# A change to a kernel

A Trainium2 kernel in Tile. Each change is traced through the code before it is run; then its result is given, and at the end why.

## The inputs

From the reference program:

~~~python
kernel_name = 'mk_gps_d1_gnn_r16_5ec06f'
~~~

The reference program's inputs, by name, type and shape:

~~~text
x: float32 [625, 768]
src: int32 [20625]
dst: int32 [20625]
edge_weight1: float32 [20625, 1]
L0_gnn_W_ah: float32 [768, 768]
L0_gnn_b_ah: float32 [768]
L0_gnn_W0: float32 [768, 768]
L0_gnn_a_src0: float32 [4, 192]
L0_gnn_a_dst0: float32 [4, 192]
L0_gnn_b0: float32 [768]
L0_gnn_W1: float32 [768, 768]
L0_gnn_a_src1: float32 [4, 192]
L0_gnn_a_dst1: float32 [4, 192]
L0_gnn_b1: float32 [768]
L0_gnn_W2: float32 [768, 768]
L0_gnn_a_src2: float32 [4, 192]
L0_gnn_a_dst2: float32 [4, 192]
L0_gnn_b2: float32 [768]
L0_gnn_W_out: float32 [2304, 768]
L0_gnn_b_out: float32 [768]
L0_mix_w_qkv: float32 [768, 2304]
L0_mix_w_proj: float32 [768, 768]
L0_mix_b_proj: float32 [768]
L0_ffn_W1_w: float32 [768, 2304]
L0_ffn_W1_b: float32 [2304]
L0_ffn_W2_w: float32 [768, 768]
L0_ffn_W2_b: float32 [768]
L0_ffn_r_w: float32 [768, 8]
L0_ffn_r_b: float32 [8]
L0_ffn_fc_w: float32 [8, 768, 3072]
L0_ffn_fc_b: float32 [8, 3072]
L0_ffn_proj_w: float32 [8, 3072, 768]
L0_ffn_proj_b: float32 [8, 768]
L0_ffn_ln1_w: float32 [768]
L0_ffn_ln1_b: float32 [768]
L0_ffn_ln2_w: float32 [768]
L0_ffn_ln2_b: float32 [768]
~~~

## The kernel

This version passes the check below. Parts that the changes do not touch are left out, as marked.

~~~python
from contextlib import ExitStack
import concourse.bass as bass
import concourse.tile as tile
from concourse import mybir
from concourse.masks import make_identity
from concourse._compat import with_exitstack
F32 = mybir.dt.float32
F16 = mybir.dt.float16
BF16 = mybir.dt.bfloat16
I32 = mybir.dt.int32
U32 = mybir.dt.uint32
AF = mybir.ActivationFunctionType
OP = mybir.AluOpType
AX = mybir.AxisListType
PSUM = bass.MemoryType.PSUM
DRAM = bass.MemoryType.DRAM
N = 625
D = 768
P = 128
TP = 125
NT = N // TP
NC = D // P
HALF = D // 2
NL = 3
GH = 4
GC = D // GH
NEXP = 8
FF = 4 * D
NF = FF // P
NH2 = 313
BANK = 512
EDGES = 20625
NEG = -1e30
@with_exitstack
def kernel_body(ctx: ExitStack, tc: tile.TileContext, a: dict, out: bass.AP):
    nc = tc.nc
    const = ctx.enter_context(tc.tile_pool(name="const", bufs=1))
    xpool = ctx.enter_context(tc.tile_pool(name="xpool", bufs=1))
    fms = ExitStack()
    small = ctx.enter_context(tc.tile_pool(name="small", bufs=4))
    dram = ctx.enter_context(tc.tile_pool(name="dram", bufs=1, space=DRAM))
    fm = fms.enter_context(tc.tile_pool(name="fm", bufs=1))
    wpool = fms.enter_context(tc.tile_pool(name="wpool", bufs=3))
    def big(name, home):
        return fm.tile([P, NC, N], F32, tag=f"big{home}", name=name)
# ... lines 46 to 56 left out
    def move_rows(engine, dst, src):
        engine.dma_start(dst[0:112], src[0:112])
        engine.dma_start(dst[112:TP], src[112:TP])
    def bcast_row(pool, vec, name):
        n = vec.shape[-1]
        t = pool.tile([P, n], F32, tag=name, name=name)
        nc.gpsimd.dma_start(t, vec.partition_broadcast(P))
        return t
# ... lines 65 to 70 left out
        ve = small.tile([TP, 1], F32, tag="ve", name=f"ve_{name}")
        nc.vector.tensor_scalar_add(ve, mv[:, 1:2], 1e-5)
        rs = small.tile([TP, 1], F32, tag="rs", name=f"rs_{name}")
        nc.gpsimd.tensor_tensor(rs, ve, mhalf[0:TP, 0:1], OP.pow)
        return mv, rs
    ident = const.tile([P, P], F32, name="ident")
    make_identity(nc, ident)
    mhalf = const.tile([P, NC], F32, name="mhalf")
    nc.vector.memset(mhalf, -0.5)
    esb = ExitStack()
    adj = esb.enter_context(tc.tile_pool(name="adj", bufs=1))
    AT = adj.tile([TP, NT, N], F32, name="AT")
    pse_ = ExitStack()
    psb = pse_.enter_context(tc.tile_pool(name="psb", bufs=4, space=PSUM))
    psm = pse_.enter_context(tc.tile_pool(name="psm", bufs=2, space=PSUM))
    def b1(name):
        return psb.tile([P, BANK], F32, tag="b1", name=name)
    def mm(name):
        return psm.tile([P, 2 * BANK], F32, tag="mm", name=name)
    def blocks(ps):
        return ps[:, 0:NT * P].rearrange("p (t n) -> p t n", t=NT)[:, :, 0:TP]
    es = ExitStack()
    apool = es.enter_context(tc.tile_pool(name="apool", bufs=1, reuse_waits="tile"))
    maskb = apool.tile([TP, NT, N], BF16, name="maskb")
    ohp = es.enter_context(tc.tile_pool(name="ohp", bufs=6, reuse_waits="tile"))
    mxp = es.enter_context(tc.tile_pool(name="mxp", bufs=1, reuse_waits="tile"))
    tc.mark_branch_hint_location("far", "LikelyTaken", engines=[
        mybir.EngineType.PE, mybir.EngineType.DVE, mybir.EngineType.Activation, mybir.EngineType.Pool, mybir.EngineType.SP])
    NJ = EDGES // TP
    NJ3 = NJ // 3
    SPREAD = 20
    idx_i = []
    loads = ExitStack()
    loads.enter_context(tc.manual_schedule(engines={mybir.EngineType.SP, mybir.EngineType.Activation}))
    for s, (name, eng) in enumerate((("src", nc.scalar), ("dst", nc.sync))):
        idx_i.append(mxp.tile([TP, N], I32, tag="row", name=f"{name}_i", bufs=3)[0:NJ3, 0:3 * TP])
        eng.dma_start(idx_i[s], a[name].rearrange("(q e) -> q e", q=NJ3))
    xs = xpool.tile([TP, NT, D], F32, name="xs")
    def load_x(t):
        move_rows(nc.scalar if t == 1 else nc.sync, xs[:, t, :], a["x"][t * TP:(t + 1) * TP, :])
# ... lines 111 to 118 left out
    brow0 = apool.tile([NC, P], F32, name="brow0")
    nc.scalar.dma_start(brow0, a["L0_gnn_b_ah"].rearrange("(c p) -> c p", p=P))
    loads.close()
    brow = apool.tile([60 - NC, P], F32, name="brow")
    def load_brow():
        r0 = 0
        for nm in ("L0_gnn_b0", "L0_gnn_b1", "L0_gnn_b2", "L0_ffn_W1_b", "L0_ffn_W2_b",
                   "L0_ffn_ln1_w", "L0_ffn_ln1_b", "L0_ffn_ln2_w", "L0_ffn_ln2_b"):
            v = a[nm] if nm != "L0_ffn_W1_b" else a[nm][2 * D:3 * D]
            nc.sync.dma_start(brow[r0:r0 + NC, :], v.rearrange("(c p) -> c p", p=P))
            r0 += NC
    iota = apool.tile([TP, N + 1], F16, name="iota")
    nc.gpsimd.iota(iota, pattern=[[1, N + 1]], base=0, channel_multiplier=0,
                   allow_small_or_imprecise_dtypes=True)
    far = apool.tile([TP, NJ], F32, name="far")
    nc.gpsimd.iota(far, pattern=[[1, NJ]], base=0, channel_multiplier=0,
                   allow_small_or_imprecise_dtypes=True)
    odd = mxp.tile([TP, N], F32, tag="qk", name="odd", bufs=3)[0:NJ3, 0:3 * TP]
    nc.gpsimd.iota(odd.rearrange("q (r e) -> q r e", r=3), pattern=[[2, 3], [0, TP]], base=1, channel_multiplier=6,
                   allow_small_or_imprecise_dtypes=True)
    A = apool.tile([TP, NT, N], F32, name="A")
    ones_col = const.tile([P, 1], F32, name="ones_col")
    nc.vector.memset(ones_col, 1.0)
    fetch = const.tile([P, 1], F32, name="fetch")
    nc.scalar.copy(fetch, ones_col)
    for b in range(NT):
        (nc.vector if b < 3 else nc.gpsimd).memset(A[:, b, :], 0.0)
# ... lines 146 to 156 stand in the diff
        xn = ohp.tile([P, D], F32, tag="xn", name=f"xn{t}", bufs=XB)[0:TP]
        nc.vector.tensor_scalar(xn, xs[:, t, :], mv[:, 0:1], rs, op0=OP.subtract, op1=OP.mult)
        return xn
    front = ExitStack()
    front.enter_context(tc.manual_schedule(engines={mybir.EngineType.PE, mybir.EngineType.Pool}))
    with tc.manual_schedule(engines={mybir.EngineType.DVE}):
        rf = [mxp.tile([P, N], F32, tag="kk", name=f"rf{s}", bufs=2)[0:NJ3, 0:3 * TP] for s in range(2)]
        nc.vector.scalar_tensor_tensor(odd, odd, -0.5 * PER, idx_i[1], op0=OP.mult, op1=OP.add)
        nc.vector.scalar_tensor_tensor(odd, odd, -1.0, odd, op0=OP.mult, op1=OP.max)
        far_s = small.tile([NJ3, 1], F32, tag="fs", name="far_s")
        nc.vector.tensor_reduce(far_s, odd, AX.X, OP.max)
        nc.vector.tensor_scalar(far_s, far_s, float(SPREAD), None, op0=OP.is_gt)
        ps = b1("psfar")
        nc.tensor.matmul(ps[0:1, 0:1], far_s, ones_col[0:NJ3], start=True, stop=True)
        missed = apool.tile([1, 1], I32, name="missed")
# ... lines 172 to 174 left out
        ps = []
        for s in range(2):
            ps.append(b1(f"ps_{s}"))
            for r in range(3):
                nc.tensor.transpose(ps[s][0:TP, r * NJ3:(r + 1) * NJ3], rf[s][:, r * TP:(r + 1) * TP], ident[0:NJ3, 0:NJ3])
        st = [row_stats(xs[:, t, :], f"x{t}") for t in range(2)]
        xn = [norm_rows(0, st[0])]
        for s, f in enumerate((src_f, dst_f)):
            nc.vector.tensor_copy(f.rearrange("p (q r) -> p r q", r=3), ps[s][0:TP, 0:NJ].rearrange("p (r q) -> p r q", r=3))
        xn.append(norm_rows(1, st[1]))
        nc.vector.scalar_tensor_tensor(far, far, -PER, dst_f, op0=OP.mult, op1=OP.add)
        nc.vector.tensor_scalar(far, far, -0.5 * PER, None, op0=OP.add)
        nc.vector.scalar_tensor_tensor(far, far, -1.0, far, op0=OP.mult, op1=OP.max)
# ... lines 188 to 195 stand in the diff
    def by_signs(j):
        return j > 5 and j % 3 > 0
    def sources(j):
        os_ = ohp.tile([TP, ST], F16, tag="os", name=f"os{j}")
        if by_signs(j):
            nc.scalar.activation(os_, iota, AF.Sign, bias=src_b[:, j:j + 1])
# ... lines 202 to 221 stand in the diff
            od_ = ohp.tile([TP, ST], F16, tag="os", name="od_far")[:, 0:N]
            nc.vector.tensor_scalar(od_, iota[:, 0:N], far[:, bass.ds(i, 1)], None, op0=OP.is_equal)
            for b in range(NT):
                ps = mm(f"far{b}")
                for lo, hi in ((0, BANK), (BANK, N)):
                    nc.tensor.matmul(ps[0:TP, lo:hi], od_[:, b * TP:(b + 1) * TP], os_[:, lo:hi], start=True, stop=True)
                nc.vector.tensor_add(A[:, b, :], A[:, b, :], ps[0:TP, 0:N])
    ab = {}
    def load_vectors(l):
        for s, nm in enumerate(("a_src", "a_dst")):
            ab[l, s] = apool.tile([P, D], F32, tag=f"ab{s}", name=f"ab{l}{s}", bufs=1)
            nc.gpsimd.dma_start(ab[l, s], a[f"L0_gnn_{nm}{l}"].rearrange("h c -> (h c)").partition_broadcast(P))
    bcol = const.tile([P, 60], F32, name="bcol")
    B_AH, B_G, B_V, B_W2, LN1W, LN1B, LN2W, LN2B = 0, 6, 24, 30, 36, 42, 48, 54
    b_proj = bcast_row(apool, a["L0_mix_b_proj"], "b_proj")
    AHEAD = 7
# ... lines 238 to 264 stand in the diff
            pt = b1(f"ptx{t}_{c0}").rearrange("p (c n) -> p c n", c=4)
            for c in range(c0, c1):
                nc.tensor.transpose(pt[:, c - c0, 0:TP], xn[:, c * P:(c + 1) * P], ident[0:TP, 0:TP])
            nc.scalar.copy(xnT[:, c0:c1, t * TP:(t + 1) * TP], pt[:, 0:c1 - c0, 0:TP])
    wa = const.tile([P, NC, 2 * NL * GH], F32, name="wa")
    wal = {}
    def load_fold(n):
        if n >= NL * NC:
            return
        l, k = divmod(n, NC)
        if k == 0:
            load_vectors(l)
        wal[n] = ohp.tile([P, D], F32, tag="wal", name=f"wal{n}", bufs=3)
        nc.sync.dma_start(wal[n], a[f"L0_gnn_W{l}"][k * P:(k + 1) * P, :])
    def fold_vectors(n):
        load_fold(n + 2)
        l, k = divmod(n, NC)
        for s in range(2):
            for h in range(GH):
                jk = ohp.tile([P, GC], F32, tag="jk", name=f"jk{n}{s}{h}", bufs=2)
                col = s * NL * GH + l * GH + h
                nc.vector.tensor_tensor_reduce(
                    jk, wal[n][:, h * GC:(h + 1) * GC], ab[l, s][:, h * GC:(h + 1) * GC],
                    1.0, 0.0, OP.mult, OP.add, wa[:, k, col:col + 1])
    HV = ((0, NH2), (NH2, N))
    def half_product(name, w, c0, hv, halves=HV):
        ps = b1(name)
        lo, hi = halves[hv]
        for k in range(NC):
            nc.tensor.matmul(ps[:, 0:hi - lo], w[:, k, c0:c0 + P], xnT[:, k, lo:hi],
                             start=(k == 0), stop=(k == NC - 1))
        return ps[:, 0:hi - lo]
    x1T = big("x1T", 1)
    def x1_slice(c, hv):
        g, cc = divmod(c, 3)
        halves = ((0, 2 * TP), (2 * TP, N))
        ps = half_product(f"psx1_{c}{hv}", wah[g], cc * P, hv, halves)
# ... lines 302 to 310 left out
    tq4 = (home[:, 9:11], apool.tile([P, 1, NH2], F32, name="tq4"))
# ... lines 312 to 315 left out
    def load_pair(n):
# ... lines 317 to 319 left out
        w4 = wt[:, 0:2 * D].rearrange("p (r k c) -> p r k c", r=2, k=NC)
        for r, (s, c) in enumerate(pair_chunks(n)):
            nc.sync.dma_start(w4[:, r], wq[:, :, s, c * P:(c + 1) * P])
        more = wt[:, 2 * D:3 * D].rearrange("p (i k c) -> p i k c", i=2, k=3)
        A = {(r, h): w4[:, r, 3 * h:3 * h + 3, :] for r in range(2) for h in range(2)}
        mix[n] = dict(A=A, S={1: A[1, 0], 2: more[:, 0], 3: more[:, 1]})
    def pair_sum(n, i):
        if n >= len(PAIRS):
            return
        A, S = mix[n]["A"], mix[n]["S"]
        if i == 0:
            nc.vector.tensor_add(S[3], A[0, 0], A[1, 0])
        elif i == 1:
            nc.vector.tensor_add(S[1], A[1, 0], A[1, 1])
        elif i == 2:
            nc.vector.tensor_add(S[2], S[1], A[0, 0])
        else:
            t = ohp.tile([P, D], F32, tag="xn", name=f"s4p5_{n}", bufs=XB)
            S[4] = t[:, 0:HALF].rearrange("p (k c) -> p k c", k=3)
            mix[n]["p5"] = t[:, HALF:HALF + NH2]
            nc.vector.tensor_add(S[4], S[2], A[0, 1])
    def pair_step(n, i, j):
        q = mix[n]
        A, S = q["A"], q["S"]
        if i == 0:
            load_pair(n + 2)
            t = ohp.tile([P, D], F32, tag="xn", name=f"p1u_{n}", bufs=XB)
            q["p1"], q["u"] = t[:, 0:NH2], t[:, HALF:HALF + NH2]
            q["X"], q["Y"] = (b1(f"{nm}_q{n}")[:, 0:NH2] for nm in ("X", "Y"))
            if n % 3 < 2:
                q["to"] = [mxp.tile([P, N], F32, tag="qk", name=f"qk{n}_{s}", bufs=3) for s in range(2)]
            else:
                q["to"] = [yT[:, c, :] for s, c in pair_chunks(n)]
        if i == 3:
            q["Z"] = b1(f"Z_q{n}")[:, 0:NH2]
        to = q["to"]
        bank, st, mv, dst, first = (
            ("X", A[0, 0], xq[0, 0], q["p1"], True), ("Y", S[3], tq[3], to[1][:, NH2:N], True),
            ("X", S[2], tq[2], q["u"], False), ("Z", A[0, 1], xq[1, 0], to[0][:, 0:NH2], True),
            ("X", S[1], tq[1], q["p5"], False), ("Y", A[1, 1], None, to[1][:, 0:NH2], False),
            ("X", S[4], xq[1, 1], to[0][:, NH2:N], False))[i]
        ps = q[bank]
        for k in range(3):
            m = mv[:, k, :] if mv is not None else tq4[k // 2][:, k % 2, :]
            nc.tensor.matmul(ps, st[:, k, :], m, start=(first and k == 0), stop=(k == 2), skip_group_check=True)
        nc.scalar.copy(dst, ps[:, NH2 - (dst.shape[-1]):NH2])
# ... lines 366 to 368 left out
        if i == 3:
            later(j + AHEAD, lambda: nc.vector.tensor_add(to[0][:, 0:NH2], to[0][:, 0:NH2], q["p1"]))
        if i == 4:
            later(j + AHEAD, lambda: nc.vector.tensor_sub(to[1][:, NH2:N], to[1][:, NH2:N], q["p5"][:, 1:NH2]))
        if i == 5:
            later(j + AHEAD, lambda: nc.vector.tensor_sub(to[1][:, 0:NH2], to[1][:, 0:NH2], q["u"]))
        if i < 6:
            return
        if n % 3 == 2:
            for r, (s, c) in enumerate(pair_chunks(n)):
                later(j + AHEAD + r, lambda r=r, c=c: nc.vector.tensor_mul(to[r], to[r], mix["kk", c]))
            return
        c = pair_chunks(n)[0][1]
        sx = small.tile([P, 2, 2], F32, tag="sx", name=f"sx{c}")
        rn = small.tile([P, 2], F32, tag="rn", name=f"rn{c}")
        sn = small.tile([P, 2], F32, tag="sn", name=f"sn{c}")
        di = small.tile([P, 1], F32, tag="di", name=f"di{c}")
        cq = small.tile([P, 1], F32, tag="cq", name=f"cq{c}")
        def sums():
            for s in range(2):
                for m, f in ((1, AF.Copy), (0, AF.Square)):
                    jq = mxp.tile([P, N], BF16, tag="jq", name=f"jq{c}_{s}{m}", bufs=1)
                    nc.scalar.activation(jq, to[s], f, accum_out=sx[:, m, s:s + 1])
        def norms():
            kk = mix["kk", c] = mxp.tile([P, N], F32, tag="kk", name=f"kk{c}", bufs=2)
            nc.gpsimd.tensor_tensor(rn, sx[:, 0, :], mhalf[:, 0:2], OP.pow)
            nc.scalar.activation(kk, to[1], AF.Square, scale=rn[:, 1:2])
        def factor():
            kk = mix["kk", c]
            nc.vector.tensor_mul(sn, sx[:, 1, :], rn)
            nc.vector.tensor_scalar(di, sn[:, 0:1], sn[:, 1:2], float(N), op0=OP.mult, op1=OP.add)
            nc.vector.reciprocal(di, di)
            nc.vector.tensor_mul(cq, rn[:, 0:1], di)
            nc.vector.scalar_tensor_tensor(kk, to[0], cq, kk, op0=OP.mult, op1=OP.mult)
        later(j + AHEAD, sums)
        later(j + AHEAD + 3, norms)
        later(j + AHEAD + 6, factor)
# ... lines 406 to 410 left out
    asT = apool.tile([2 * NH, N], F32, name="asT")
    def terms(hv):
        lo, hi = HV[hv]
        ps = b1(f"psas{hv}")
        for k in range(NC):
            nc.tensor.matmul(ps[0:2 * NH, 0:hi - lo], wa[:, k, :], x1T[:, k, lo:hi], start=(k == 0), stop=(k == NC - 1))
        nc.scalar.copy(asT[:, lo:hi], ps[0:2 * NH, 0:hi - lo])
    def node_terms():
        nc.gpsimd.dma_start(row_d, asT)
        ps = b1("psad")
        for t in range(NT):
            nc.tensor.transpose(ps[0:TP, t * 2 * NH:(t + 1) * 2 * NH], asT[:, t * TP:(t + 1) * TP],
                                ident[0:2 * NH, 0:2 * NH])
        nc.scalar.copy(asd.rearrange("p t h -> p (t h)"), ps[0:TP, 0:NT * 2 * NH])
        nc.scalar.mul(as02, asd[:, :, 0:NH], 0.2)
    def head_row(p, half):
        row = mxp.tile([TP, N], F32, tag="row", name=f"row{p}_{half}", bufs=3)
        nc.gpsimd.dma_start(row, row_d[p].partition_broadcast(TP))
        return row
    def head_max(p, row, blks):
        for i in blks:
            jk = mxp.tile([TP, N], BF16, tag="jm", name=f"jm{p}_{i}", bufs=1)
            nc.vector.tensor_tensor_reduce(jk, row, maskb[:, i, :], 1.0, -3e38, OP.add, OP.max, mx[:, i, p:p + 1])
    work = [(2, lambda j, c=c, hv=hv: x1_slice(c, hv)) for hv in range(2) for c in range(NC)]
    work += [(len(steps), lambda j, n=n, steps=steps: [pair_step(n, i, j) for i in steps])
             for n in range(len(PAIRS)) for steps in ((0, 1), (2, 3), (4, 5, 6))]
    total = sum(w for w, fn in work)
    work = iter(work)
    def row_sums(i):
        if i == 0:
            nc.vector.tensor_sub(tq[1], xq[0, 0], xq[0, 1])
        elif i == 1:
            nc.vector.scalar_tensor_tensor(tq[2], tq[1], -1.0, xq[1, 1], op0=OP.mult, op1=OP.subtract)
# ... lines 444 to 454 left out
    def tile_work(j):
# ... lines 456 to 464 left out
            piece(j)
            n_done += size
        if j == 3:
            load_pair(0)
        if j in (14, 18, 22, 26):
            row_sums((j - 14) // 4)
        if j in (28, 29, 30, 31):
            pair_sum(0, j - 28)
        if j == 33:
            load_pair(1)
        if j in sums_at:
            pair_sum(*sums_at.pop(j))
        if 10 <= j < 10 + 4 * NL * NC and j % 4 == 2:
            fold_vectors((j - 10) // 4)
        if j in (84, 87):
            terms((j - 84) // 3)
        if j == 90:
            node_terms()
        if 92 <= j < 92 + 4 * NT and j % 4 == 0:
            t = (j - 92) // 4
            nc.vector.tensor_add(xs[:, t, :], xs[:, t, :], b_proj[0:TP])
        if j >= 97 and (j - 97) % 4 == 0 and p0 < NH:
            head_max(p0, rowt.pop(p0), range(2))
            p0 += 1
        if j >= 91 and len(rowt) < 3 and p0 + len(rowt) < NH:
            p = p0 + len(rowt)
            rowt[p] = head_row(p, 0)
    with tc.manual_schedule(engines={mybir.EngineType.DVE}):
        pb = b1("pb0")
        nc.tensor.transpose(pb[:, 0:NC], brow0, ident[0:NC, 0:NC])
        nc.scalar.copy(bcol[:, 0:NC], pb[:, 0:NC])
        for t in range(2):
            first_rows(t, xn[t])
        load_ah(1)
# ... lines 499 to 501 left out
        first_rows(2, xn[2])
# ... lines 503 to 506 left out
        pb = b1("pb")
        nc.tensor.transpose(pb[:, 0:60 - NC], brow, ident[0:60 - NC, 0:60 - NC])
        nc.scalar.copy(bcol[:, NC:], pb[:, 0:60 - NC])
    front.close()
    with tc.manual_schedule(engines={mybir.EngineType.DVE, mybir.EngineType.PE}):
        for j in range(6, NJ):
            tile_work(j)
        run_due(NJ + 100)
        wproj = {0: load_w(rows(a["L0_mix_w_proj"], 0, HALF), "wproj0")}
        pspr = {}
        def project(g, t):
            ps = pspr[g, t] = b1(f"pspr{g}_{t}")
            for k in range(NC):
# ... lines 520 to 525 stand in the diff
        nc.vector.tensor_sub(t1, b11, b12)
        nc.vector.scalar_tensor_tensor(t2, t1, -1.0, b22, op0=OP.mult, op1=OP.subtract)
        nc.vector.tensor_sub(t3, b12, b22)
        nc.vector.tensor_add(t4, t2, b21)
    def column_sums(wp, t):
        b_side(wp[0][:, 0:3], wp[1][:, 0:3], wp[0][:, 3:6], wp[1][:, 3:6], *(t[:, i] for i in range(4)))
    def node_sums(src, sv):
        a11, a21, a12, a22 = (src[:, 3 * j:3 * j + 3, 2 * TP * i:2 * TP * (i + 1)] for j in range(2) for i in range(2))
        nc.vector.tensor_add(sv[:, 0], a21, a22)
        nc.vector.tensor_add(sv[:, 1], sv[:, 0], a11)
        nc.vector.tensor_add(sv[:, 2], a11, a21)
# ... lines 537 to 541 left out
    gp = gat.enter_context(tc.tile_pool(name="gp", bufs=1, reuse_waits="tile"))
    adn = asd[:, :, NH:2 * NH]
    nc.vector.tensor_add(mx, mx, adn)
    nc.vector.scalar_tensor_tensor(mx, mx, 0.2, mx, op0=OP.mult, op1=OP.max)
    r12 = const.tile([TP, NT, 2, NH], F32, name="r12")
    for t in range(NT):
        nc.vector.tensor_sub(r12[:, t, 0, :], adn[:, t, :], mx[:, t, :])
        nc.vector.scalar_tensor_tensor(r12[:, t, 1, :], adn[:, t, :], 0.2, mx[:, t, :],
                                       op0=OP.mult, op1=OP.subtract)
    hs, nodeT = {}, {}
    h_homes = list(range(15))
    def plain_block(ps, t, src, w, first=True, last=True):
        for k in range(NC):
            nc.tensor.matmul(ps[0:TP, 0:HALF], src[:, k, t * TP:(t + 1) * TP], w[:, k, :],
                             start=(first and k == 0), stop=(last and k == NC - 1))
    def h_tile(u, t):
        home = h_homes.pop(0)
        h = gp.tile([TP, 2, GC + 1], F32, tag=f"h{home}", name=f"h{u}_{t}")
        nc.gpsimd.memset(h[:, :, GC:GC + 1], 1.0)
        hs[u, t] = (h, home)
        return h[:, :, 0:GC]
    def layer_h(l):
# ... lines 564 to 570 left out
        def product(ps, st, mv, first):
            for k in range(3):
                nc.tensor.matmul(ps, st(k), mv(k), start=(first and k == 0), stop=(k == 2), skip_group_check=True)
# ... lines 574 to 581 left out
        def left():
            b_side(w[0][:, 0:3], w[1][:, 0:3], w[0][:, 3:6], w[1][:, 3:6], *ts)
            for i in range(2):
                al.append(b1(f"alh{l}{i}")[0:TP, 0:HALF])
                product(al[i], of_x(0, 0, i), of_w(0, 0), True)
                p1.append(gp.tile([TP, HALF], F32, tag="p1", name=f"p1h{l}{i}", bufs=2))
                nc.scalar.copy(p1[i], al[i])
            for i in range(2):
                product(al[i], of_x(0, 1, i), of_w(1, 0), False)
                nc.scalar.copy(h_tile(2 * l, i), two(al[i]))
        def last():
            for g in range(2):
                ps = b1(f"psh{l}{g}")
                plain_block(ps, NT - 1, x1T, w[g])
                nc.scalar.copy(h_tile(2 * l + g, NT - 1), two(ps[0:TP, 0:HALF]))
        def rest(i):
            be, ga, de = (b1(f"{nm}h{l}{i}")[0:TP, 0:HALF] for nm in ("be", "ga", "de"))
# ... lines 599 to 610 left out
        return left, last, lambda: list(rest(0)), lambda: list(rest(1)), rest
    def head_steps(p, pts):
        rb = gp.tile([TP, 2, N], F32, tag="rb", name=f"rb{p}", bufs=2)
        nc.gpsimd.dma_start(rb, rT_d[:, p, :].partition_broadcast(TP))
        def first(t):
            u1 = gp.tile([TP, N], F32, tag="u1", name=f"u{p}_{t}", bufs=2)
            nc.scalar.activation(u1, rb[:, 0, :], AF.Identity, bias=asd[:, t, p:p + 1])
            return u1
        u1 = first(0)
        for t in range(NT):
            pt = gp.tile([TP, N], F32, tag="pt", name=f"pt{p}_{t}", bufs=10)
            nc.vector.scalar_tensor_tensor(pt, rb[:, 1, :], as02[:, t, p:p + 1], u1, op0=OP.add, op1=OP.max)
            if t + 1 < NT:
                u1 = first(t + 1)
            nc.scalar.activation(pt, pt, AF.Exp)
            nc.vector.scalar_tensor_tensor(pt, pt, 1.0, AT[:, t, :], op0=OP.min, op1=OP.mult)
            pts.append(pt)
# ... lines 628 to 632 left out
    def head_agg(p, pts, node):
        u, hd = divmod(p, 2)
        for i in range(NT):
            ps = b1(f"psg{p}_{i}")
            for s in range(NT):
                nc.tensor.matmul(ps[0:TP, 0:GC + 1], pts[s][:, i * TP:(i + 1) * TP], hs[u, s][0][:, hd, :],
                                 start=(s == 0), stop=(s == NT - 1))
            den = small.tile([TP, 1], F32, tag="den", name=f"den{p}_{i}")
            nc.vector.tensor_scalar_add(den, ps[0:TP, GC:GC + 1], 1e-16)
            nc.vector.reciprocal(den, den)
            nc.scalar.activation(node[i][:, hd * GC:(hd + 1) * GC], ps[0:TP, 0:GC], AF.Copy, scale=den)
    def unit_out(u, node):
# ... lines 645 to 647 left out
        for j in range(3):
            c = g * 3 + j
            ps = mm(f"psnt{u}_{j}")
            for i in range(NT):
                nc.tensor.transpose(blocks(ps)[:, i, :], node[i][:, j * P:(j + 1) * P], ident[0:TP, 0:TP])
# ... lines 653 to 656 left out
    begin.enter_context(tc.manual_schedule(engines={mybir.EngineType.PE, mybir.EngineType.Activation, mybir.EngineType.DVE}))
    big3 = big("sums1", 3).rearrange("p k n -> p (k n)")
# ... lines 659 to 665 left out
    for g in range(2):
        if g:
            wproj[g] = load_w(rows(a["L0_mix_w_proj"], g * HALF, (g + 1) * HALF), f"wproj{g}")
        for t in range(NT):
            if (g, t) not in pspr:
                project(g, t)
            ps = pspr[g, t]
            xd = xs[:, t, g * HALF:(g + 1) * HALF]
            nc.vector.tensor_add(xd, ps[0:TP, 0:HALF], xd)
    ps = mm("psrT")
    for t in range(NT):
        nc.tensor.transpose(blocks(ps)[0:2 * NH, t, :], r12[:, t, :, :].rearrange("p s h -> p (s h)"), ident[0:TP, 0:TP])
# ... lines 678 to 685 left out
    steps = head_steps(0, pts)
    first_rest = parts[4](0)
    next(steps)
    next(steps)
    next(first_rest)
    list(steps)
# ... lines 692 to 694 left out
    for p in range(NH):
        u, hd = divmod(p, 2)
        if hd == 0:
            node = [gp.tile([TP, HALF], F32, tag="node", name=f"node{u}_{t}", bufs=7) for t in range(NT)]
# ... lines 699 to 708 left out
    def row_products(name, pool, src, wp, s_, t, place, between=None):
# ... lines 710 to 718 left out
        def product(ps, i, sa, sb, first):
            for k in range(3):
                nc.tensor.matmul(ps, st(sa, k, i), mv(sb, k), start=(first and k == 0), stop=(k == 2),
                                 skip_group_check=True)
        def tmp(nm, i):
            return pool.tile([TP, HALF], F32, tag=nm, name=f"{nm}{i}_{name}", bufs=2)
        def put(tg, ps):
            dst, base = place(*tg)
            nc.vector.tensor_add(dst, ps, base)
        al, p1, m1 = [], [], mm(f"m1_{name}")
        for i in range(2):
            al.append((b1(f"al_{name}") if i == 0 else m1)[0:TP, 0:HALF])
            product(al[i], i, "a11", "b11", True)
            p1.append(tmp("p1", i))
            nc.scalar.copy(p1[i], al[i])
# ... lines 734 to 738 left out
        for i in range(2):
            if i == 0:
                be, ga, de = (b1(f"{nm}_{name}")[0:TP, 0:HALF] for nm in ("be", "ga", "de"))
            else:
                m2 = mm(f"m2_{name}")
                be, ga, de = m1[0:TP, BANK:BANK + HALF], m2[0:TP, 0:HALF], m2[0:TP, BANK:BANK + HALF]
# ... lines 745 to 752 left out
            dst = place(2 + i, 1)[0]
            nc.vector.tensor_sub(dst, dst, p5)
            product(ga, i, "s4", "b22", False)
            put((i, 1), ga)
            dst = place(i, 1)[0]
            nc.vector.tensor_add(dst, dst, u)
            product(de, i, "a22", "t4", False)
            put((2 + i, 0), de)
            dst = place(2 + i, 0)[0]
            nc.vector.tensor_sub(dst, dst, u)
    def w_out(l, g, pool=None):
        v = rows(a["L0_gnn_W_out"][l * D:(l + 1) * D, :], g * HALF, (g + 1) * HALF)
        if pool is None:
            return load_w(v, f"wout{g}_{l}")
        w = pool.tile([P, NC, HALF], F32, tag="wr", name=f"wout{g}_{l}", bufs=2)
# ... lines 768 to 773 left out
    wop = wos.enter_context(tc.tile_pool(name="wop", bufs=1, reuse_waits="tile"))
    wo.append([w_out(1, g, wop) for g in range(2)])
    acc = wop.tile([TP, NT, D], F32, name="acc")
    b_out = bcast_row(wop, a["L0_gnn_b_out"], "b_out")
    def fifth(ls):
        for g in range(2):
            ps = b1(f"pso{g}_{ls[0]}")
# ... lines 781 to 785 left out
    for l in range(NL):
# ... lines 787 to 789 left out
        if l == 1:
            wo.append([w_out(2, 0), w_out(2, 1)])
# ... lines 792 to 795 left out
    def to_cm(src, dst, t, name):
        ps = mm(name)
        p6 = ps[:, 0:NC * P].rearrange("p (c n) -> p c n", c=NC)
        for c in range(NC):
            nc.tensor.transpose(p6[:, c, 0:TP], src[:, c * P:(c + 1) * P], ident[0:TP, 0:TP])
        nc.scalar.copy(dst[:, :, t * TP:(t + 1) * TP], p6[:, :, 0:TP])
    xlT = big("xlT", 0)
    def next_rows(t):
        nc.vector.scalar_tensor_tensor(xs[:, t, :], acc[:, t, :], 0.0, xs[:, t, :], op0=OP.max, op1=OP.add)
        mv, rs = row_stats(xs[:, t, :], f"l{t}")
        xl = wop.tile([TP, D], F32, tag="xl", name=f"xl{t}", bufs=4)
        nc.vector.tensor_scalar(xl, xs[:, t, :], mv[:, 0:1], rs, op0=OP.subtract, op1=OP.mult)
# ... lines 808 to 815 left out
    fp = att.enter_context(tc.tile_pool(name="fp", bufs=1, reuse_waits="tile"))
    b_qk = bcast_row(fp, a["L0_ffn_W1_b"][0:2 * D], "b_qk")
# ... lines 818 to 823 left out
    qk = fp.tile([TP, NT, 2 * D], F32, name="qk_rows")
    scr = dram.tile([D, N], F32, name="scr")
    def sums_of_columns(name):
        return fp.tile([P, 4 * 3 * HALF], F32, tag="tv", name=name)
    def qk_rows(g):
# ... lines 829 to 836 left out
        def last_block():
            for i in range(2):
                ps = b1(f"psqk{g}{i}")
                plain_block(ps, NT - 1, xlT, w[i])
                dst, base = place(NT - 1, i)
                nc.vector.tensor_add(dst, ps[0:TP, 0:HALF], base)
        row_products(f"qk{g}", fp, xlT, w, sums, tw, place, last_block)
    prob = {}
    def scores(c):
        ps = b1(f"pss{c}")
        for t in range(NT):
            nc.tensor.matmul(ps[:, 0:P], qk[:, t, c * P:(c + 1) * P], qk[:, t, D + c * P:D + (c + 1) * P],
                             start=(t == 0), stop=(t == NT - 1))
        sc = prob[c] = fp.tile([P, P], F32, tag="sc", name=f"sc{c}", bufs=NC)
        nc.vector.scalar_tensor_tensor(sc, ps[:, 0:P], float(N) ** -0.5, hmask, op0=OP.mult, op1=OP.add)
        nm = small.tile([P, 1], F32, tag="nm", name=f"nm{c}")
        nc.vector.tensor_reduce(nm, sc, AX.X, OP.max, negate=True)
# ... lines 854 to 857 left out
    def turn(c):
        pt = b1(f"pst{c}")
        nc.tensor.transpose(pt[:, 0:P], prob[c], ident)
        scT = prob[c] = fp.tile([P, P], F32, tag="scT", name=f"scT{c}", bufs=NC)
        nc.scalar.copy(scT, pt[:, 0:P])
    tx = {}
    def value_sums():
        home = big("tx", 3).rearrange("p k n -> p (k n)")[:, 0:9 * NH2].rearrange("p (i k n) -> p i k n", i=3, k=3)
        tx.update({i: home[:, i - 1] for i in (1, 2, 3)})
        tx[4] = fp.tile([P, 2 * D], F32, tag="b_qk", name="tx4")[:, 0:3 * NH2].rearrange("p (k n) -> p k n", k=3)
        b_side(xlT[:, 0:3, VN[0]], xlT[:, 0:3, VN[1]], xlT[:, 3:6, VN[0]], xlT[:, 3:6, VN[1]], *(tx[i] for i in (1, 2, 3, 4)))
    def values(j):
        def A(r, h):
# ... lines 871 to 873 left out
        nc.vector.tensor_add(sw[:, 0], A(1, 0), A(1, 1))
        nc.vector.tensor_add(sw[:, 1], sw[:, 0], A(0, 0))
        nc.vector.tensor_add(sw[:, 2], A(0, 0), A(1, 0))
        nc.vector.tensor_add(sw[:, 3], sw[:, 1], A(0, 1))
        def product(ps, st, mv, first):
            for k in range(3):
                nc.tensor.matmul(ps, st[:, k, :], mv[:, k, :], start=(first and k == 0), stop=(k == 2), skip_group_check=True)
        al, be, ga, de = (b1(f"{nm}_v{j}")[:, 0:NH2] for nm in ("al", "be", "ga", "de"))
# ... lines 882 to 884 left out
        product(al, A(0, 0), xlT[:, 0:3, VN[0]], True)
        nc.scalar.copy(p1, al)
# ... lines 887 to 891 left out
        dst, b = put(1, 1)
        nc.vector.scalar_tensor_tensor(dst, de, b, p5, op0=OP.add, op1=OP.subtract)
        yield
        product(al, A(0, 1), xlT[:, 3:6, VN[0]], False)
        dst, b = put(0, 0)
        nc.scalar.activation(dst, al, AF.Identity, bias=b)
        product(ga, sw[:, 3], xlT[:, 3:6, VN[1]], False)
        dst, b = put(0, 1)
        nc.vector.scalar_tensor_tensor(dst, ga, b, u, op0=OP.add, op1=OP.add)
        product(de, A(1, 1), tx[4], False)
        dst, b = put(1, 0)
        nc.vector.scalar_tensor_tensor(dst, de, b, u, op0=OP.add, op1=OP.subtract)
        yield
    def weigh(c):
        po = mm(f"psoa{c}")
        for lo, hi in ((0, BANK), (BANK, N)):
            nc.tensor.matmul(po[:, lo:hi], prob[c], vT[:, c, lo:hi], start=True, stop=True)
# ... lines 909 to 911 left out
    o2 = scr.rearrange("c n -> (c n)").rearrange("(n c) -> n c", c=D)
    o2T = big("o2T", 1)
    def back(t):
        orow = fp.tile([TP, D], F32, tag="rowt", name=f"orow{t}", bufs=3)
# ... lines 916 to 926 left out
    for g in range(2):
        wv[g] = load_w(rows(a["L0_ffn_W1_w"], 2 * D + g * HALF, 2 * D + (g + 1) * HALF), f"w1v{g}")
# ... lines 929 to 931 left out
    steps = [s for j in range(3) for s in [values(j)] * 2]
# ... lines 933 to 936 left out
    for v in steps[0:2]:
        next(v)
    turn(3)
    for v in steps[2:4]:
# ... lines 941 to 946 left out
    next(steps[4])
    gather(3)
    to_cm(orow[0], o2T, 0, "pso20")
    w2.append(load_w(rows(a["L0_ffn_W2_w"], HALF, D), "w2_1"))
    next(steps[5])
# ... lines 952 to 960 left out
    nc.vector.tensor_tensor(rww, rw, bcol[:, LN1W:LN1W + NC].to_broadcast([P, NC, NEXP]), OP.mult)
    r_sums = const.tile([1, 2, NEXP], F32, name="r_sums")
    ps = b1("psrs")
# ... lines 964 to 969 left out
    def all_mean(v, n, name, bank=b1):
        ps = bank(f"psam_{name}")
# ... lines 972 to 975 left out
    def global_norm(stats, shift, wc, bc, ntot, name, bank=b1):
# ... lines 977 to 979 left out
        nc.vector.scalar_tensor_tensor(mv[:, 1:2], mv[:, 0:1], mv[:, 0:1], mv[:, 1:2], op0=OP.mult, op1=OP.add)
        am = all_mean(mv, 2, name, bank)
        gv = small.tile([P, 1], F32, tag="gv", name=f"gv_{name}")
        nc.vector.scalar_tensor_tensor(gv, am[:, 0:1], am[:, 0:1], am[:, 1:2], op0=OP.mult, op1=OP.subtract)
        nc.vector.tensor_scalar(gv, gv, -ntot / (ntot - 1.0), 1e-12, op0=OP.mult, op1=OP.add)
# ... lines 985 to 1000 left out
    for hv in range(2):
        lo, hi = HV[hv]
        for c in range(NC):
            g, cc = divmod(c, 3)
            ps = b1(f"psw2{hv}{c}")
            for k in range(NC):
                nc.tensor.matmul(ps[:, 0:hi - lo], w2[g][:, k, cc * P:(cc + 1) * P], o2T[:, k, lo:hi],
                                 start=(k == 0), stop=(k == NC - 1))
            nc.vector.scalar_tensor_tensor(hT[:, c, lo:hi], ps[:, 0:hi - lo], bcol[:, B_W2 + c:B_W2 + c + 1],
                                           xlT[:, c, lo:hi], op0=OP.add, op1=OP.add)
            nc.vector.bn_stats(st1[:, hv, c, :], hT[:, c, lo:hi])
# ... lines 1012 to 1021 left out
    gm, gr = global_norm(st1.rearrange("p a b c -> p (a b) c"), shift, LN1W, LN1B, float(N * D), "n1")
    ps_r = b1("psrt")
    for k in range(NC):
        nc.tensor.matmul(ps_r[0:1, 0:NEXP], chan[:, k, 0:1], rww[:, k, :], start=(k == 0), stop=(k == NC - 1))
    ps_w = b1("psidle")
    for i in range(9):
        nc.tensor.matmul(ps_w[:, 0:NH2], mean_w[0:TP], xs[:, i % NT, 0:NH2], start=True, stop=True)
    att.close()
    mp = ctx.enter_context(tc.tile_pool(name="mp", bufs=1, side="right", reuse_waits="tile"))
# ... lines 1031 to 1033 left out
    nc.vector.scalar_tensor_tensor(lg, r_sums[:, 0, :], ngm, ps_r[0:1, 0:NEXP], op0=OP.mult, op1=OP.add)
    nc.vector.scalar_tensor_tensor(lg, lg, gr[0:1], r_sums[:, 1, :], op0=OP.mult, op1=OP.add)
# ... lines 1036 to 1043 left out
    first_sums.enter_context(tc.manual_schedule(engines={mybir.EngineType.DVE}))
    for c in range(NC):
        if c in (2, 5):
            nc.scalar.activation(x3[:, c, 0:N], hT[:, c, :], AF.Identity, bias=gbi[:, c:c + 1], scale=gsc[:, c:c + 1])
        else:
            nc.vector.tensor_scalar(x3[:, c, 0:N], hT[:, c, :], gsc[:, c:c + 1], gbi[:, c:c + 1],
                                    op0=OP.mult, op1=OP.add)
    fms.close()
    pse_.close()
    moe = ExitStack()
    ep = moe.enter_context(tc.tile_pool(name="ep", bufs=1, reuse_waits="tile"))
    psq = ctx.enter_context(tc.tile_pool(name="psq", bufs=8, space=PSUM, reuse_waits="tile"))
# ... lines 1056 to 1070 left out
    def seven(name, ws, b, parts=False):
        def product(ps, s, blk, first):
            n = 3 * len(ws)
            for k in range(n):
                nc.tensor.matmul(ps[:, 0:NH2], ws[k // 3][:, s, k % 3, :], b[blk](k),
                                 start=(first and k == 0), stop=(k == n - 1), skip_group_check=True)
        def bank(nm):
            return psq.tile([P, BANK], F32, tag="q", name=f"{nm}_{name}")
        def tmp(nm):
            return ep.tile([P, NH2], F32, tag=nm, name=f"{nm}_{name}", bufs=2)
        al, be, ga, de = bank("al"), bank("be"), bank("ga"), bank("de")
        product(al, A11, "11", True)
        p1 = tmp("p1")
        nc.scalar.copy(p1, al[:, 0:NH2])
# ... lines 1085 to 1104 left out
    HF = NF // 2
    def fc_weights(k, f, sums=True):
        fcw = a["L0_ffn_fc_w"][bass.ds(ex[k], 1), :, :].rearrange("e (k p) f -> p (e k) f", p=P)
        return load_quarters(f"wf{k}_{f}", lambda i, j: fcw[:, 3 * j:3 * j + 3, (f + HF * i) * P:(f + HF * i + 1) * P], sums)
    w_next = fc_weights(0, 0, False)
    ex.append(nc.sync.value_load(tix[0:1, 1:2], min_val=0, max_val=NEXP - 1))
    def gates():
# ... lines 1112 to 1120 left out
        ps = psq.tile([P, BANK], F32, tag="q", name="pstv")
# ... lines 1122 to 1125 left out
        for k in range(2):
# ... lines 1127 to 1129 left out
            ps = psq.tile([P, BANK], F32, tag="q", name=f"pser{k}")
            nc.tensor.transpose(ps[:, 0:NF + NC], er, ident[0:NF + NC, 0:NF + NC])
            ec = mp.tile([P, NF + NC], F32, tag="ec", name=f"ec{k}", bufs=2)
            nc.vector.tensor_copy(ec, ps[:, 0:NF + NC])
            ebc.append(ec)
        pbias = mp.tile([P, NC], F32, name="pbias")
        nc.vector.tensor_scalar_mul(pbias, ebc[0][:, NF:], vals[:, 0:1])
        nc.vector.scalar_tensor_tensor(pbias, ebc[1][:, NF:], vals[:, 1:2], pbias, op0=OP.mult, op1=OP.add)
# ... lines 1138 to 1141 left out
    nc.vector.scalar_tensor_tensor(xt[:, 1], xt[:, 0], -1.0, x3[:, 3:6, NB], op0=OP.mult, op1=OP.subtract)
# ... lines 1143 to 1152 left out
    for c in range(NC):
        nc.gpsimd.tensor_scalar(dg[:, c, :], ident, bcol[:, LN2W + c:LN2W + c + 1], None, op0=OP.mult)
    ln2w = bcast_row(mp, a["L0_ffn_ln2_w"], "ln2w")
    nvals = mp.tile([P, 1], F32, name="nvals")
    GU = 6
    for k in range(2):
        prw = a["L0_ffn_proj_w"][bass.ds(ex[k], 1), :, :].rearrange("e (f p) c -> p (e f) c", p=P)
        for u0 in range(0, HF, GU):
            hb = []
            for f in range(u0, u0 + GU):
                w, w_next = w_next or fc_weights(k, f), None
                cs = seven(f"f{k}_{f}", [w], bx)
# ... lines 1165 to 1169 left out
                h = [ep.tile([P, NH2], F32, tag=f"h{q}", name=f"h{q}_{k}_{f}", bufs=GU + 2) for q in range(4)]
# ... lines 1171 to 1173 left out
                t = [ep.tile([P, NH2], F32, tag=f"t{q}", name=f"t{q}_{k}_{f}", bufs=GU + 2) for q in (1, 2, 4)]
                b_side(*h, t[0], t[1], h[1], t[2])
                hb.append(dict(zip(("11", "t3", "21", "22", "t1", "t2", "t4"), h + t)))
            bh = {q: (lambda i, q=q: hb[i][q]) for q in hb[0]}
            if (k, u0) == (1, 0):
                ln2b = ep.tile([P, 7, 3, P], F32, tag="wq", name="ln2b", bufs=4).rearrange("p i k c -> p (i k c)")[:, 0:D]
                nc.sync.dma_start(ln2b, a["L0_ffn_ln2_b"].partition_broadcast(P))
                for t in range(NT):
                    nc.vector.tensor_add(xs[:, t, :], xs[:, t, :], ln2b[0:TP])
            for c in range(3):
                ws = []
                for g in range(GU // 3):
                    f = u0 + 3 * g
                    ws.append(load_quarters(f"wp{k}_{u0}_{c}_{g}", lambda i, j: prw[:, f + HF * j:f + HF * j + 3, (c + 3 * i) * P:(c + 3 * i + 1) * P]))
                last = k == 1 and u0 + GU == HF
                cs = seven(f"p{k}_{u0}_{c}", ws, bh, parts=last and c == 2)
                for q in range(4):
                    cc = c + 3 * (q // 2)
                    lo, hi = (0, NH2) if q % 2 == 0 else (NH2, N)
                    dst, src = zT[:, cc, lo:hi], cs[q]
                    if isinstance(src, tuple):
                        src, less = src
                        nc.vector.scalar_tensor_tensor(dst, less[:, 0:hi - lo], nvals, dst, op0=OP.mult, op1=OP.add)
                    nc.vector.scalar_tensor_tensor(dst, src[:, 0:hi - lo], vals[:, k:k + 1], dst, op0=OP.mult, op1=OP.add)
                    if last:
                        nc.vector.bn_stats(st2[:, 2 * cc + q % 2, :], dst)
                if k == 1 and u0 + GU == HF and c == 0:
                    shift = small.tile([P, 2], F32, tag="gmv", name="gmv_z")
                    nc.vector.bn_aggr(shift, st2[:, 0:2, :].rearrange("p a b -> p (a b)"))
                    shift = all_mean(shift, 2, "z", lambda nm: psq.tile([P, BANK], F32, tag="q", name=nm))[:, 0:1]
    moe.close()
    fp = ctx.enter_context(tc.tile_pool(name="fp", bufs=1, reuse_waits="tile"))
# ... lines 1206 to 1211 left out
    for at in ["am", early[0]] + late[0:3] + early[1:] + late[3:]:
# ... lines 1213 to 1223 left out
    ends.enter_context(tc.manual_schedule(engines={mybir.EngineType.PE}))
    for at in early:
        z_rows(*at, dg, True)
    gm, gr = global_norm(st2, shift, LN2W, LN2B, float(N * D), "n2", lambda nm: banks["am"])
    for at in late[0:4]:
        x_rows(*at)
    ends.enter_context(tc.manual_schedule(engines={mybir.EngineType.DVE, mybir.EngineType.Activation,
                                                   mybir.EngineType.Pool, mybir.EngineType.SP}))
# ... lines 1232 to 1246 left out
    for i, at in enumerate([next(w) for w in (e, l, l, e, l, l, e, l, l, e)]):
        t, g = at
        ps, dst = banks[at][0:TP, 0:HALF], fin[:, t, half(g)]
        if at in early:
# ... lines 1251 to 1280 left out
~~~

## The check

Each version is built for the chip and then run in the instruction-level simulator with its race detector on. The run must end, and the outputs must be finite and agree with the reference within bounds. A version can fail by a data race, a semaphore race, a deadlock, NaN or inf, wrong values, a read of memory that it has not written, or a refusal by the build. The simulator fills memory that was never written with NaN and refuses most reads of bytes that still belong to an earlier tile. Tile gives a tile its slot at its first write; tiles of one tag take their slots in the order in which the code first writes them, while other ready work may be reordered; a deadlock over slots is found when the kernel is built.

## Change 1, to the kernel above

~~~diff
--- before.py
+++ after.py
@@ -146,11 +146,15 @@
     src_f = apool.tile([TP, NJ], F32, name="src_f")
     dst_f = apool.tile([TP, NJ], F32, name="dst_f")
     PER = N * TP / EDGES
-    def blocks_of(j):
+    BASE = (0, 72, 144, 216, 284, 356, 428, N - TP)
+    def window_of(j):
         mid = PER * j + 0.5 * PER
-        return [b for b in range(NT) if b * TP <= mid + SPREAD + 1 and (b + 1) * TP - 1 >= mid - SPREAD - 1]
-    last_of = {b: max(j for j in range(NJ) if b in blocks_of(j)) for b in range(NT)}
-    first_of = {b: min(j for j in range(NJ) if b in blocks_of(j)) for b in range(NT)}
+        lo, hi = max(0, mid - SPREAD - 1), min(N - 1, mid + SPREAD + 1)
+        w = min(w for w in range(len(BASE)) if hi <= BASE[w] + TP - 1)
+        assert BASE[w] <= lo
+        return w
+    tiles_of = {w: [j for j in range(NJ) if window_of(j) == w] for w in range(len(BASE))}
+    windows_of = {b: [w for w in range(len(BASE)) if BASE[w] < (b + 1) * TP and b * TP < BASE[w] + TP] for b in range(NT)}
     XB = 3
     def norm_rows(t, stats=None):
         mv, rs = stats or row_stats(xs[:, t, :], f"x{t}")
@@ -188,8 +192,6 @@
         nc.vector.tensor_scalar(far, far, float(SPREAD), None, op0=OP.is_gt)
         src_b = apool.tile([TP, NJ], F32, name="src_b")
         nc.vector.tensor_scalar(src_b, src_f, -1.0, -0.5, op0=OP.mult, op1=OP.add)
-        dst_all = apool.tile([TP, NJ], F32, name="dst_all")
-        nc.vector.tensor_copy(dst_all, dst_f)
         nc.vector.scalar_tensor_tensor(dst_f, far, -2.0 * N, dst_f, op0=OP.mult, op1=OP.add)
         xn.append(norm_rows(2))
     ST = N + 1
@@ -202,20 +204,23 @@
         else:
             nc.vector.tensor_scalar(os_, iota, src_f[:, j:j + 1], None, op0=OP.is_gt)
         return os_
-    def count(ps, b, os_, dst, j, first, last):
-        od_ = ohp.tile([TP, TP], F16, tag="od", name=f"od{j}_{b}")
+    def count(ps, w, os_, dst, j, first, last):
+        od_ = ohp.tile([TP, TP], F16, tag="od", name=f"od{j}")
         if by_signs(j):
-            nc.vector.tensor_scalar(od_, iota[:, b * TP:(b + 1) * TP], dst[:, j:j + 1], 0.5, op0=OP.is_equal, op1=OP.mult)
+            nc.vector.tensor_scalar(od_, iota[:, BASE[w]:BASE[w] + TP], dst[:, j:j + 1], 0.5, op0=OP.is_equal, op1=OP.mult)
         else:
-            nc.vector.tensor_scalar(od_, iota[:, b * TP:(b + 1) * TP], dst[:, j:j + 1], None, op0=OP.is_equal)
+            nc.vector.tensor_scalar(od_, iota[:, BASE[w]:BASE[w] + TP], dst[:, j:j + 1], None, op0=OP.is_equal)
         for lo, hi in ((0, BANK), (BANK, ST)):
             nc.tensor.matmul(ps[0:TP, lo:hi], od_, os_[:, lo:hi], start=first, stop=last)
     for b in range(NT):
         nc.gpsimd.tensor_copy(A[:, b, b * TP:(b + 1) * TP], ident[0:TP, 0:TP])
+    shift_w = apool.tile([TP, 3 * TP], F16, name="shift_w")
+    nc.gpsimd.memset(shift_w, 0.0)
+    nc.gpsimd.tensor_copy(shift_w[:, TP:2 * TP], ident[0:TP, 0:TP])
     again = nc.values_load(missed[0:1, 0:1], min_val=0, max_val=1)
     with tc.If(again, preferred_fallthrough_block=True, label="far"):
-        nc.vector.tensor_scalar(far, far, 2.0 * N, -2.0 * N, op0=OP.mult, op1=OP.add)
-        nc.vector.tensor_add(far, far, dst_all)
+        nc.vector.tensor_scalar(far, far, 4.0 * N, -2.0 * N, op0=OP.mult, op1=OP.add)
+        nc.vector.tensor_add(far, far, dst_f)
         with tc.For_i(0, NJ, 1) as i:
             os_ = ohp.tile([TP, ST], F16, tag="os", name="os_far")[:, 0:N]
             nc.vector.tensor_scalar(os_, iota[:, 0:N], src_f[:, bass.ds(i, 1)], None, op0=OP.is_equal)
@@ -238,27 +243,51 @@
     due = {}
     def later(j, fn):
         due.setdefault(j, []).append(fn)
-    def adjacency(b, ps):
-        nc.vector.tensor_sub(A[:, b, :], A[:, b, :], ps[0:TP, 0:N])
-        nc.vector.tensor_add(A[:, b, :], A[:, b, :], ps[0:TP, 1:ST])
+    cnt, win, ps_b = {}, {}, {}
+    def block_products(b):
+        ps_b[b] = []
+        for lo, hi in ((0, BANK), (BANK, N)):
+            ps = b1(f"psb{b}_{lo}")
+            for w in windows_of[b]:
+                d = TP - (BASE[w] - b * TP)
+                nc.tensor.matmul(ps[0:TP, 0:hi - lo], shift_w[:, d:d + TP], win[w][:, lo:hi], start=(w == windows_of[b][0]),
+                                 stop=(w == windows_of[b][-1]))
+            ps_b[b].append((lo, hi, ps))
+    def adjacency(b):
+        for lo, hi, ps in ps_b[b]:
+            nc.vector.tensor_add(A[:, b, lo:hi], A[:, b, lo:hi], ps[0:TP, 0:hi - lo])
         nc.vector.tensor_scalar(maskb[:, b, :], A[:, b, :], 0.5, NEG, op0=OP.is_lt, op1=OP.mult)
-        if b < NT - 1:
-            transposed(b)
     def transposed(b):
         for s0, s1 in ((0, 3), (3, NT)):
             pt = b1(f"psA{b}_{s0}").rearrange("p (s n) -> p s n", s=4)
             for s in range(s0, s1):
                 nc.tensor.transpose(pt[0:TP, s - s0, 0:TP], A[:, b, s * TP:(s + 1) * TP], ident[0:TP, 0:TP])
             nc.scalar.copy(AT[:, s0:s1, b * TP:(b + 1) * TP], pt[0:TP, 0:s1 - s0, 0:TP])
-    cnt = {}
+    def window_steps(w):
+        if not win:
+            t = [ohp.tile([TP, 2 * D], F16, tag="xn", name=f"win{i}", bufs=3) for i in range(2)]
+            win.update({w: t[w // 2 % 2][:, w % 2 * N:(w % 2 + 1) * N] for w in range(len(BASE))})
+            win["steps"] = ohp.tile([TP, D], F32, tag="xn", name="steps", bufs=3)[:, 0:N]
+        nc.scalar.copy(win["steps"], cnt[w][0:TP, 0:N])
+    def window_counts(w):
+        nc.vector.tensor_sub(win[w], cnt[w][0:TP, 1:ST], win["steps"])
+    def finish_block(b, j):
+        later(j + AHEAD + 3, lambda: block_products(b))
+        later(j + 2 * AHEAD + 3, lambda: adjacency(b))
+        later(j + 2 * AHEAD + 4, lambda: transposed(b))
     def count_edges(j):
         os_ = sources(j)
-        for b in blocks_of(j):
-            if j == first_of[b]:
-                cnt[b] = mm(f"cnt{b}")
-            count(cnt[b], b, os_, dst_f, j, j == first_of[b], j == last_of[b])
-            if j == last_of[b]:
-                later(j + AHEAD, lambda b=b: adjacency(b, cnt[b]))
+        w = window_of(j)
+        first, last = tiles_of[w][0], tiles_of[w][-1]
+        if j == first:
+            cnt[w] = mm(f"cnt{w}")
+        count(cnt[w], w, os_, dst_f, j, j == first, j == last)
+        if j == last:
+            later(j + AHEAD, lambda: window_steps(w))
+            later(j + AHEAD + 1, lambda: window_counts(w))
+            for b in range(NT - 1):
+                if w == windows_of[b][-1]:
+                    finish_block(b, j)
     xnT = big("xnT", 0)
     def first_rows(t, xn):
         for c0, c1 in ((0, 4), (4, NC)):
@@ -520,6 +549,9 @@
                 nc.tensor.matmul(ps[0:TP, 0:HALF], yT[:, k, t * TP:(t + 1) * TP], wproj[g][:, k, :],
                                  start=(k == 0), stop=(k == NC - 1))
         project(0, 0)
+        block_products(NT - 1)
+        adjacency(NT - 1)
+        project(0, 1)
         transposed(NT - 1)
     assert next(work, None) is None and p0 == NH
     def b_side(b11, b12, b21, b22, t1, t2, t3, t4):
~~~

### Trace

1. The diff, hunk by hunk.
 - `blocks_of`, `first_of` and `last_of` give way to `BASE`, `window_of`, `tiles_of` and `windows_of`: eight 125-row windows.
 - `dst_all` and its copy are removed.
 - `count` writes one `od_` per tile j, sliced at `BASE[w]`. `shift_w` [125,375] F16 is added in apool. The far branch now uses `4.0 * N` and `dst_f`.
 - `block_products` takes two `b1` banks (tag `b1`, 4 bufs). `adjacency` reads them. `window_steps` and `window_counts` make three long-lived tiles in ohp, tag `xn`, bufs=3. `count_edges` schedules all of these.
 - The tail runs block 4's products, its adjacency, `project(0, 1)`, then `transposed`.

2. Window arithmetic. PER = 625*125/20625 = 3.788. Window ends are 124, 196, 268, 340, 408, 480, 552, 624.
 - Window 0 needs mid + 21 <= 124, so j <= 26. The later last tiles are 45, 64, 83, 101, 120, 139, 164.
 - At the first tile of window 1, lo > 124 - 42 = 82, against BASE 72. The others give 154/144, 226/216, 298/284, 366/356, 438/428 and 510/500. The assert `BASE[w] <= lo` holds.
 - Edges further than SPREAD have `dst_f` moved by -2N, so they match no window.

3. Does the far branch lose `dst_all`? `far` is 0 or 1. For far=1 the value is 4N - 2N + (dst - 2N) = dst. For far=0 it is dst - 2N, which is negative and matches nothing. These are small integers, exact in fp32. Closed by `tensor_scalar(far, far, 4.0 * N, -2.0 * N...)`.

4. Shift matrix. `shift_w[k, 125+k]` is 1, so the output row is m = k + 125 - d = k + BASE[w] - 125b, which is right.
 - windows_of is {0,1}, {1,2,3}, {2,3,4,5}, {3 excluded: 4,5,6}, {6,7}. Window 3 covers rows 216 to 340, and block 2 ends at 374, so block 3 needs only windows from BASE > 250.
 - Offsets lie within -124..124, so d is 1..249 and d+125 <= 374: inside 375 columns.
 - Rows outside 0..124 fall off and belong to the neighbouring block. The memset and the identity copy write all of `shift_w` before its first read.

5. Operands. `tensor_sub(win[w], cnt[w][...], win["steps"])` has one PSUM input and one SBUF input, and an SBUF output, which is legal. The difference is an integer edge count, exact in F16 at such sizes. Step differences give 1 only at n == src, both for `is_gt` and for half-weighted Sign. Both matmul operands are F16.

6. Are window halves overwritten while needed? Windows w and w+4 share a half.
 - Window 0 is read by block 0's products at j = 45+10 = 55, and window 4 is written at 101+8 = 109.
 - Window 1: last read 93, overwritten at 128. Window 2: last read 130, overwritten at 147. Window 3: last read 130, overwritten after the loop. No values are lost.

7. Slots of tag `xn`. `XB = 3`, and the new tiles say `bufs=3` too. A slot is 3072 bytes. `[TP, 2*D]` F16 is also 3072, so the bytes fit. The question is who holds the three slots and for how long.
 - `steps` is first written by `nc.scalar.copy(win["steps"], ...)` at j = 26+7 = 33. Its last reader is `window_counts(7)`, due at 172, so inside `run_due(NJ + 100)`.
 - `win0` is first written at j = 34. Window 5 in it is written at 120+8 = 128 and read by block 3's products at 139+10 = 149.
 - `win1` is first written by window 2 at j = 64+8 = 72. It lives until `block_products(NT - 1)` after the loop.
 From j = 72 on, these three tiles need all three slots until about j = 149.

8. Other users of the tag in that span. `pair_sum(n, 3)` takes `ohp.tile([P, D], F32, tag="xn", name=f"s4p5_{n}", bufs=XB)`, written by a DVE `tensor_add`. `pair_step(n, 0, j)` takes `p1u_{n}` with the same tag, written by `nc.scalar.copy`.
 - Both are live together: S[4] is read at i=6, p5 is written at i=4 and read at +AHEAD, and p1 and u are read at +AHEAD.
 - So one pair needs two slots on top of the three: five against three.

9. Could the pair work end before j = 72 or start after the windows? The pace lines in `tile_work` are left out. The printed ones bound it: `pair_sum(0, 3)` is at j = 31, before `steps` is written. The work list starts with 12 slices of weight 2, then seven steps per pair, and `assert next(work, None) is None` after the loop requires all of it to be issued by then. The `node_terms` and `head_row` work at 90 and later does not take `xn`. All the pair work would have to fit outside the windows' life. Yet s4p5_0 already holds a slot at 31 and cannot be freed until pair 0's step 6, and a run paced over about 159 tiles puts most pairs between 48 and 160.

10. Does a wait resolve itself? Take the first `s4p5_n` met with `steps`, `win0` and `win1` resident. Its DVE add waits for a slot. The earliest release is `win0`, whose last read needs `window_counts(5)`, a DVE instruction at j = 128.
 - The loop runs under `manual_schedule(engines={DVE, PE})`, so DVE keeps the written order and that later instruction cannot pass the blocked add.
 - If `win1` is met first with both pair tiles resident, DVE waits at j = 72 for a pair tile, whose final reads are themselves later DVE work. Either way a cycle closes. `steps`, reused by all eight windows, cannot be released between windows because it is one tile.

11. Banks, briefly. `block_products(b)` holds two `b1` tiles from PE's j+10 to DVE's j+17, while a pair holds X, Y and then Z: five against four. DVE is tied to PE by six `od` slots, fewer than AHEAD = 7. This is a second possible slot cycle. Its exact meeting depends on the omitted pacing.

12. The tail: `project(0, 1)` fills `pspr[0, 1]`, and the later loop tests `(g, t) not in pspr`, so there is no double product.

13. Weighing. Arithmetic, shapes and window reuse hold. The three loop-long tiles in the three-slot `xn` tag leave nothing for the pairs' two tiles on an in-order DVE. The forecast is a slot deadlock found when the kernel is built, with the `b1` banks as a second route to the same end.
 - Correction to step 4: block 3 spans 375..499, so its windows are those with BASE between 251 and 499: 284 (w=4), 356 and 428, as listed.

Verdict before the run: it deadlocks (chance of passing: 8 in 100).

### Result

The version deadlocked.

~~~text
DeadlockException: Deadlock detected!
Tile sums1_2702 (needed by I-2703, InstTensorTensor from kernel.py::694) is waiting for a slot of tag 'big3' of pool 'fm' (bufs=1); all of that tag's slots are held by tq_281.
Tile ab20_1065 (needed by I-1066, InstDMACopy from kernel.py::238) is waiting for a slot of tag 'ab0' of pool 'apool' (bufs=1); all of that tag's slots are held by ab10_714.
Tile ab21_1067 (needed by I-1068, InstDMACopy from kernel.py::238) is waiting for a slot of tag 'ab1' of pool 'apool' (bufs=1); all of that tag's slots are held by ab11_716.
Tile wqkv3_1049 (needed by I-1050, InstDMACopy from kernel.py::351) is waiting for a slot of tag 'w' of pool 'wpool' (bufs=3); all of that tag's slots are held by wqkv0_441, wqkv1_822, wqkv2_868.
Tile p1u_0_871 (needed by I-879, InstTensorCopy from kernel.py::394) is waiting for a slot of tag 'xn' of pool 'ohp' (bufs=3); all of that tag's slots are held by s4p5_0_796, steps_812, win0_810.
Tile wal12_1069 (needed by I-1070, InstDMACopy from kernel.py::307) is waiting for a slot of tag 'wal' of pool 'ohp' (bufs=3); all of that tag's slots are held by wal10_943, wal11_1006, wal9_890.
If the tiles on a line above must be live at the same time, raise bufs= for their tag or give some of them another tag.
  line 1309, in kernel: with _tile.TileContext(nc) as tc:
~~~

## Trying a fix

Steps 7 to 10 found this fault: on tag 'xn' of pool 'ohp' (bufs=3), p1u_0_871 waits while s4p5_0_796, steps_812 and win0_810 hold every slot. This repair leaves xn to the pairs. Folding each window at once also cures block 1's mask, due at j = 100 though head_max reads it from 97.

~~~diff
--- before.py
+++ after.py
@@ -244,17 +244,12 @@
     def later(j, fn):
         due.setdefault(j, []).append(fn)
-    cnt, win, ps_b = {}, {}, {}
-    def block_products(b):
-        ps_b[b] = []
+    cnt = {}
+    def block_product(b, w, win):
+        d = TP - (BASE[w] - b * TP)
         for lo, hi in ((0, BANK), (BANK, N)):
-            ps = b1(f"psb{b}_{lo}")
-            for w in windows_of[b]:
-                d = TP - (BASE[w] - b * TP)
-                nc.tensor.matmul(ps[0:TP, 0:hi - lo], shift_w[:, d:d + TP], win[w][:, lo:hi], start=(w == windows_of[b][0]),
-                                 stop=(w == windows_of[b][-1]))
-            ps_b[b].append((lo, hi, ps))
+            ps = b1(f"psb{b}_{w}_{lo}")
+            nc.tensor.matmul(ps[0:TP, 0:hi - lo], shift_w[:, d:d + TP], win[:, lo:hi], start=True, stop=True)
+            nc.vector.tensor_add(A[:, b, lo:hi], A[:, b, lo:hi], ps[0:TP, 0:hi - lo])
     def adjacency(b):
-        for lo, hi, ps in ps_b[b]:
-            nc.vector.tensor_add(A[:, b, lo:hi], A[:, b, lo:hi], ps[0:TP, 0:hi - lo])
         nc.vector.tensor_scalar(maskb[:, b, :], A[:, b, :], 0.5, NEG, op0=OP.is_lt, op1=OP.mult)
     def transposed(b):
@@ -264,16 +259,14 @@
                 nc.tensor.transpose(pt[0:TP, s - s0, 0:TP], A[:, b, s * TP:(s + 1) * TP], ident[0:TP, 0:TP])
             nc.scalar.copy(AT[:, s0:s1, b * TP:(b + 1) * TP], pt[0:TP, 0:s1 - s0, 0:TP])
-    def window_steps(w):
-        if not win:
-            t = [ohp.tile([TP, 2 * D], F16, tag="xn", name=f"win{i}", bufs=3) for i in range(2)]
-            win.update({w: t[w // 2 % 2][:, w % 2 * N:(w % 2 + 1) * N] for w in range(len(BASE))})
-            win["steps"] = ohp.tile([TP, D], F32, tag="xn", name="steps", bufs=3)[:, 0:N]
-        nc.scalar.copy(win["steps"], cnt[w][0:TP, 0:N])
-    def window_counts(w):
-        nc.vector.tensor_sub(win[w], cnt[w][0:TP, 1:ST], win["steps"])
+    def fold_window(w):
+        win = mxp.tile([TP, N], F16, tag="jm", name=f"win{w}", bufs=1)
+        nc.scalar.copy(win, cnt[w][0:TP, 0:N])
+        nc.vector.tensor_sub(win, cnt[w][0:TP, 1:ST], win)
+        for b in range(NT):
+            if w in windows_of[b]:
+                block_product(b, w, win)
     def finish_block(b, j):
-        later(j + AHEAD + 3, lambda: block_products(b))
-        later(j + 2 * AHEAD + 3, lambda: adjacency(b))
-        later(j + 2 * AHEAD + 4, lambda: transposed(b))
+        later(j + AHEAD + 1, lambda: adjacency(b))
+        later(j + AHEAD + 2, lambda: transposed(b))
     def count_edges(j):
         os_ = sources(j)
@@ -284,6 +277,5 @@
         count(cnt[w], w, os_, dst_f, j, j == first, j == last)
         if j == last:
-            later(j + AHEAD, lambda: window_steps(w))
-            later(j + AHEAD + 1, lambda: window_counts(w))
+            later(j + AHEAD, lambda: fold_window(w))
             for b in range(NT - 1):
                 if w == windows_of[b][-1]:
@@ -550,5 +542,4 @@
                                  start=(k == 0), stop=(k == NC - 1))
         project(0, 0)
-        block_products(NT - 1)
         adjacency(NT - 1)
         project(0, 1)
~~~

Each window now takes the one jm slot from its copy to its last shift product, with no other jm tile between, and xn returns to its former users. Products take one b1 bank at a time, beside at most X, Y and Z. F16 holds the half-integer steps exactly, and block 1's mask comes at j = 91. The risks are left-out lines, SBUF with shift_w added, and banks held by project(0, 1) after the loop. Chance of passing: 77 in 100.

The patched version passed the check.

The run confirms that no slot cycle remains and that outputs agree; it was not run on a chip. The patch cures the fault. It gives up summing a block's windows in PSUM, which makes 28 adds into `A` out of 10, and the span of AHEAD between products and adds. The early mask of block 1 and the single `b1` bank at a time were not tested alone. The forecast of free banks rests partly on left-out lines.

## Why change 1 failed

Deciding rule, from the code and the message: a tile keeps its slot until its last access, and tag `xn` has three slots. Before the change no window tile used `xn` during the loop, so the pair's two tiles fitted.

A build that stops during ordering leaves no program.

The trace in hindsight. Steps 7 and 8 decided it: loop-long `steps` and `win0` beside two tiles per pair in three slots.

Step 10 is incomplete where it says "Either way a cycle closes": it offers only a DVE add with `win1` resident or `win1` arriving at 72. The stop came with `win1` absent, and the waiter was the scalar copy into `p1u_0`. The product at i=2 adds into bank `X`, which that copy must read first, so PE waits there. The read of S[4] at i=6 and the counts of the later windows, on which `steps` and `win0` depend, come after it in PE's written order. Step 10's second case cannot arise either: `steps`, `win0` and both tiles of a pair are four tiles in three slots. Step 13's "three loop-long tiles" therefore overstates what was needed.

Step 9 placed the pairs by a guess at left-out pacing lines. The result settles that pair 0 starts while `steps` and `win0` are held.

Step 11's `b1` cycle is not in the message and was not run separately. The patched version lacks that demand, since each fold takes one bank at a time.

The window arithmetic of steps 2, 4 and 6 recounts correctly, with the correction to step 4. The trace did not compare `adjacency(1)`, due at j = 100, with the first `head_max` at 97, which reads `maskb` for blocks 0 and 1. No run reached that read in the failing order.

To carry over. When a change puts tiles that live across a loop into an existing tag, count them with every tile the old users hold at once against `bufs`, starting at the earliest overlap. A count above `bufs` by itself only makes a tile wait; it deadlocks when all of the tag's slots are held and every holder's last access must come after the waiting write, by data or by an engine's kept order. Sharing one tile among many windows keeps its slot until the last of them. When a change delays a write, compare its new place with the first reader.
